# A change to a kernel

A Trainium2 kernel in raw Bass. Each change is traced through the code before it is run; then its result is given, and at the end why.

## The inputs

From the reference program:

~~~python
kernel_name = 'mk_decoder_preln_d4_seqx_r8_79ee2e'
~~~

The reference program's inputs, by name, type and shape:

~~~text
x: float32 [16, 128, 256]
ctx_1024: float32 [16, 128, 128]
fside_BxSx2_0: float32 [16, 128, 2]
mask_BxS2_bf1: bool [16, 128]
L0_attn_q_w: float32 [256, 256]
L0_attn_q_b: float32 [256]
L0_attn_k_w: float32 [256, 256]
L0_attn_k_b: float32 [256]
L0_attn_v_w: float32 [256, 256]
L0_attn_v_b: float32 [256]
L0_attn_o_w: float32 [256, 256]
L0_attn_o_b: float32 [256]
L0_xattn_Wq: float32 [256, 256]
L0_xattn_Wkv: float32 [128, 512]
L0_xattn_Wout: float32 [256, 256]
L0_xattn_bout: float32 [256]
L0_ffn_lut: float32 [16]
L0_ffn_gate_idx: int32 [688, 256]
L0_ffn_up_idx: int32 [688, 256]
L0_ffn_down_idx: int32 [256, 688]
L1_attn_Wq: float32 [256, 256]
L1_attn_bq: float32 [256]
L1_attn_Wk: float32 [256, 64]
L1_attn_bk: float32 [64]
L1_attn_Wv: float32 [256, 64]
L1_attn_bv: float32 [64]
L1_attn_Wo: float32 [64, 256]
L1_attn_bo: float32 [256]
L1_xattn_Wq: float32 [256, 2048]
L1_xattn_Wk: float32 [128, 1024]
L1_xattn_Wv: float32 [128, 1024]
L1_xattn_Wo: float32 [2048, 256]
L1_ffn_router_w: float32 [32, 256]
L1_ffn_e_bias: float32 [32]
L1_ffn_W_gate: float32 [32, 256, 128]
L1_ffn_W_up: float32 [32, 256, 128]
L1_ffn_W_down: float32 [32, 128, 256]
L1_ffn_shared_gate: float32 [256, 256]
L1_ffn_shared_up: float32 [256, 256]
L1_ffn_shared_down: float32 [256, 256]
L2_attn_Wq: float32 [256, 256]
L2_attn_bq: float32 [256]
L2_attn_Wk: float32 [64, 256]
L2_attn_bk: float32 [64]
L2_attn_Wv: float32 [64, 256]
L2_attn_bv: float32 [64]
L2_attn_Wo: float32 [256, 256]
L2_attn_bo: float32 [256]
L2_attn_q_gain: float32 [16]
L2_xattn_Wq: float32 [256, 256]
L2_xattn_bq: float32 [256]
L2_xattn_Wk: float32 [128, 256]
L2_xattn_bk: float32 [256]
L2_xattn_Wv: float32 [128, 256]
L2_xattn_bv: float32 [256]
L2_xattn_Wkv_dca: float32 [128, 512]
L2_xattn_bkv_dca: float32 [512]
L2_xattn_qn_w: float32 [16]
L2_xattn_qn_b: float32 [16]
L2_xattn_kn_w: float32 [16]
L2_xattn_kn_b: float32 [16]
L2_xattn_kn_dca_w: float32 [16]
L2_xattn_kn_dca_b: float32 [16]
L2_xattn_Wo: float32 [256, 256]
L2_xattn_bo: float32 [256]
L2_ffn_w_router: float32 [256, 8]
L2_ffn_w1: float32 [8, 256, 176]
L2_ffn_w2: float32 [8, 176, 256]
L2_ffn_w3: float32 [8, 256, 176]
L2_ffn_ws1: float32 [256, 352]
L2_ffn_ws2: float32 [352, 256]
L2_ffn_ws3: float32 [256, 352]
L3_attn_w_qkv: float32 [6144, 256]
L3_attn_w_out: float32 [256, 2048]
L3_xattn_Wq: float32 [256, 2048]
L3_xattn_Wk: float32 [128, 2048]
L3_xattn_Wv: float32 [128, 2048]
L3_xattn_Wo: float32 [2048, 256]
L3_xattn_gq: float32 [128]
L3_xattn_gk: float32 [128]
L3_ffn_router_weight: float32 [16, 256]
L3_ffn_e_bias: float32 [16]
L3_ffn_w_up: float32 [16, 256, 128]
L3_ffn_w_down: float32 [16, 128, 256]
L3_ffn_shared_up: float32 [256, 512]
L3_ffn_shared_down: float32 [512, 256]
~~~

## The kernel

This version passes the check below. Parts that the changes do not touch are left out, as marked.

~~~python
from contextlib import ExitStack
import numpy as np
import concourse.bass as bass
from concourse import mybir
ALU = mybir.AluOpType
ACT = mybir.ActivationFunctionType
# ... lines 7 to 12 stand in the diff
D = 256
KD = D // P
DCTX = 128
GRP = 4
NG = NB // GRP
LN_EPS = 1e-5
# ... lines 19 to 24 stand in the diff
def held(eng, sem, value):
    if not isinstance(value, int) or value > SPARE:
        eng.wait_ge(sem, value)
def pick(ap, i):
    return ap[:, bass.ds(i, 1)]
class Layer:
    def __init__(self, nc, name):
        self.nc, self.name, self.stack, self.sems = nc, name, ExitStack(), []
    def __enter__(self):
        return self
    def sb(self, name, shape, dtype=F32):
        return self.stack.enter_context(self.nc.sbuf_tensor(f"{self.name}_{name}", shape, dtype))
    def sem(self, name):
        s = self.nc.alloc_semaphore(f"{self.name}_{name}")
        self.sems.append(s)
        return s
    def __exit__(self, *exc):
        if exc[0] is None:
            self.nc.clear_and_free_semaphores(self.sems)
            self.nc.all_engine_barrier()
        self.stack.close()
        return False
class Core:
    def __init__(self, nc, ctx, consts):
        self.nc = nc
        sb = lambda n, s, d=F32: ctx.enter_context(nc.sbuf_tensor(n, s, d))
        self.x = sb("x_res", [P, NB, D])
        self.ident = sb("ident", [P, P])
        self.ones = sb("ones", [P, P])
        self.minus_half = sb("minus_half", [P, 32])
        self.far = sb("far", [P, 16384])
        self.near = sb("near", [P, 12288])
        self.arrived = {}
        self.bank = [ctx.enter_context(nc.psum_tensor(f"bank{i}", [P, 512], F32)) for i in range(8)]
def claim(nc, core, arena, at, name, parts):
    arrived = nc.alloc_semaphore(f"{name}_weights_in")
    views, todo = [], []
    for source, rows, shape in parts:
        n = int(np.prod(shape))
        flat = arena[0:rows, at:at + n]
        names = " ".join(f"d{i}" for i in range(len(shape)))
        sizes = {f"d{i}": s for i, s in enumerate(shape)}
        views.append(flat.rearrange(f"p ({names}) -> p {names}", **sizes))
        todo.append((flat, source))
        at += n
    def fetch(sp):
        for flat, source in todo:
            sp.dma_start(flat, source).then_inc(arrived, 16)
    return views, (arrived, 16 * len(parts)), fetch
def load_constants(nc, core, x_in, ident_in, prefetch=()):
    with Layer(nc, "begin") as L:
        loaded = L.sem("loaded")
        with nc.Block() as block:
            @block.sync
            def _(sp):
                sp.dma_start(core.x[:, :, :], x_in.rearrange("b p d -> p b d")).then_inc(loaded, 16)
                sp.dma_start(core.ident[:, :], ident_in).then_inc(loaded, 16)
                for fetch in prefetch:
                    fetch(sp)
                sp.wait_ge(loaded, 32)
            @block.vector
            def _(dve):
                nc.vector.memset(core.ones[:, :], 1.0)
                nc.vector.memset(core.minus_half[:, :], -0.5)
def store_result(nc, core, out):
    with Layer(nc, "end") as L:
        stored = L.sem("stored")
        with nc.Block() as block:
            @block.sync
            def _(sp):
                sp.dma_start(out.rearrange("b p d -> p b d"), core.x[:, :, :]).then_inc(stored, 16)
                sp.wait_ge(stored, 16)
def top_first(nc, dve, v, k, n, iota, work, sel):
    eq, top = work["eq"], work["top"]
    rows = v.shape[1]
    wide = [P, rows, n]
    for r in range(k):
        dve.drain()
        nc.vector.tensor_reduce(top, v, AX.X, ALU.max)
        dve.drain()
        nc.vector.tensor_tensor(eq, v, top.unsqueeze(2).to_broadcast(wide), ALU.is_equal)
# ... lines 106 to 110 left out
        nc.vector.tensor_tensor(eq, eq, top.unsqueeze(2).to_broadcast(wide), ALU.is_equal)
        dve.drain()
        if r == 0:
            nc.vector.tensor_copy(sel, eq)
        else:
            nc.vector.tensor_tensor(sel, sel, eq, ALU.add)
        nc.vector.scalar_tensor_tensor(v, eq, NEG, v, ALU.mult, ALU.add)
    dve.drain()
def ffn_layer(nc, core, name, w_in, w_down, width, act, router=None, per=1, prefetch=()):
    gated = act == "silu"
    slices = w_in.shape[0]
    halves = 2 if gated else 1
    experts = router["experts"] if router else 0
# ... lines 124 to 157 stand in the diff
            def _(sp):
                def load(n, u):
                    sp.dma_start(wi[u][:, :, :, :].rearrange("p a k w -> p (a k w)"),
                                 w_in[bass.ds(n, 1), :, :].rearrange("a p w -> (a p) w")
                                 ).then_inc(wi_loaded[u], 16)
                    sp.dma_start(wd[u][:, :], w_down[bass.ds(n, 1), :, :].rearrange("a p w -> (a p) w")
                                 ).then_inc(wd_loaded[u], 16)
                if router:
                    sp.dma_start(wr[:, :, :], router["w"].rearrange("(k p) e -> p k e", k=KD)
                                 ).then_inc(router_in, 16)
                    router["load"](sp, L, router_in)
                load(0, 0)
                load(1, 1)
                for fetch in prefetch:
                    fetch(sp)
# ... lines 173 to 224 stand in the diff
                        b = GRP * g + t
                        y = b_y[2 * (g % 2) + t // 2][:, 256 * (t % 2):256 * (t % 2) + 256]
                        last = nc.vector.scalar_tensor_tensor(
                            core.x[:, b, :], y, combine[:, b, bass.ds(n, 1)], core.x[:, b, :],
                            ALU.mult, ALU.add)
                    last.then_inc(y_added, 1)
                for u in range(2):
                    for g in range(NG):
# ... lines 233 to 279 stand in the diff
                    with act_.Fori(1, slices // 2) as i:
                        for f in range(8):
# ... lines 282 to 333 stand in the diff
                        up(4 * u + g, 0, u, g)
                        if 4 * u + g:
                            down(4 * u + g - 1, 0, u if g else 0, (g - 1) % NG)
                if slices > 2:
                    with pe.Fori(1, slices // 2) as i:
                        for u in range(2):
                            for g in range(NG):
                                up(8 * i + 4 * u + g, i, u, g)
                                if g:
                                    down(8 * i + 4 * u + g - 1, i, u, g - 1)
                                else:
                                    down(8 * i + 4 * u - 1, i - (1 - u), 1 - u, NG - 1)
                down(4 * slices - 1, slices // 2 - 1, 1, NG - 1)
def make_router(nc, core, w, bias, iotas, experts, groups, top_groups, top, scale, eps,
                placed=None, below=None, per=1):
    size = experts // groups if groups else 0
    capacity = placed is not None
    r = {"w": w, "experts": experts, "placed": placed}
    r["loads"] = 16 * (2 + (bias is not None) + (groups > 0) + (capacity > 0))
    wide = [P, NB, experts]
    def load(sp, L, router_in):
        r["iota"] = L.sb("iota", [P, NB, experts])
        sp.dma_start(r["iota"][:, :, :].rearrange("p b e -> p (b e)"), iotas[0]).then_inc(router_in, 16)
        if bias is not None:
            r["bias"] = L.sb("bias", [P, experts])
# ... lines 359 to 365 left out
    def spread(combine):
        return combine[:, :, 0:experts * per].rearrange("p b (e r) -> p b e r", r=per)
    def choose(dve, L, scores, combine, scored, picked, counted, router_in):
# ... lines 369 to 374 left out
        if bias is not None:
            nc.vector.tensor_tensor(v[:, :, :], scores[:, :, :],
                                    r["bias"][:, :].unsqueeze(1).to_broadcast(wide), ALU.add)
        else:
            nc.vector.tensor_copy(v[:, :, :], scores[:, :, :])
        if groups:
# ... lines 381 to 402 left out
            nc.vector.tensor_tensor(m, m, g3.unsqueeze(2).to_broadcast([P, NB * groups, size]), ALU.mult)
        top_first(nc, dve, v[:, :, :], top, experts, r["iota"][:, :, :],
                  {"eq": eq[:, :, :], "top": top_v[:, :]}, sel[:, :, :])
        nc.vector.tensor_tensor(v[:, :, :], sel[:, :, :], scores[:, :, :], ALU.mult)
        dve.drain()
        nc.vector.tensor_reduce(top_v[:, :], v[:, :, :], AX.X, ALU.add)
        dve.drain()
        if eps:
            nc.vector.tensor_scalar(top_v[:, :], top_v[:, :], eps, None, ALU.add)
            dve.drain()
        nc.vector.reciprocal(top_v[:, :], top_v[:, :])
        dve.drain()
        nc.vector.tensor_tensor(v[:, :, :], v[:, :, :],
                                top_v[:, :].unsqueeze(2).to_broadcast(wide), ALU.mult)
# ... lines 417 to 423 stand in the diff
        dve.wait_ge(counted, 1)
        total = [eq, L.sb("total", wide)]
        nc.vector.memset(total[0][:, 0, :], 0.0)
        nc.vector.tensor_copy(total[0][:, 1:, :], core.bank[1][:, 0:(NB - 1) * experts].rearrange(
            "p (b e) -> p b e", b=NB - 1))
        at, step = 0, 1
        while step < NB:
            dve.drain()
            a, b = total[at], total[1 - at]
            nc.vector.tensor_copy(b[:, 0:step, :], a[:, 0:step, :])
            nc.vector.tensor_tensor(b[:, step:, :], a[:, step:, :], a[:, 0:NB - step, :], ALU.add)
            at, step = 1 - at, 2 * step
        nc.vector.tensor_scalar(sel[:, :, :], sel[:, :, :], -float(NB * P), float(NB * P), ALU.mult, ALU.add)
        dve.drain()
        nc.vector.tensor_tensor(total[at][:, :, :], total[at][:, :, :],
                                core.bank[0][:, 0:NB * experts].rearrange("p (b e) -> p b e", b=NB), ALU.add)
        dve.drain()
        nc.vector.tensor_tensor(placed.places[:, :, :], total[at][:, :, :], sel[:, :, :],
                                ALU.add).then_inc(picked, 1)
    def count(pe, L, picked, counted):
        if not capacity:
            return
        pe.wait_ge(picked, 1)
        flat = r["sel"][:, :, :].rearrange("p b e -> p (b e)")
        nc.tensor.matmul(core.bank[0][:, 0:NB * experts], r["below"][:, :], flat, start=True, stop=True)
        nc.tensor.matmul(core.bank[1][:, 0:NB * experts], core.ones[:, :], flat, start=True, stop=True
                         ).then_inc(counted, 1)
# ... lines 451 to 457 stand in the diff
        self.weights = L.sb("weights", [P, NB, experts])
        self.x_hi = L.sb("x_hi", [P, NB, D], F16)
        self.x_lo = L.sb("x_lo", [P, NB, D], F16)
def placed_experts_layer(nc, core, name, w_in, w_down, placed, experts, capacity, tables):
    G = 4
    K_UP, K_DOWN = 1, 2
    with Layer(nc, name) as L:
        sb, sem = L.sb, L.sem
        two = lambda n, shape, t=F32: [sb(f"{n}{u}", shape, t) for u in range(2)]
        w_at = lambda u: core.far[:, 1024 * u:1024 * u + 512].rearrange("p (a k w) -> p a k w", a=2, k=KD)
        wi = [w_at(u) for u in range(2)]
        wd = [core.far[:, 1024 * u + 512:1024 * u + 512 + D] for u in range(2)]
        place_iota = sb("place_iota", [P, capacity])
        token_iota = sb("token_iota", [P, NB * P], F16)
        w16 = sb("w16", [P, NB, experts, 2], F16)
        sel = two("sel", [P, NB, capacity], F16)
        facts = two("facts", [P, NB, 3], F16)
# ... lines 475 to 479 left out
        y_hi, y_lo = (sb(n, [capacity, G, D], F16) for n in ("y_hi", "y_lo"))
        back = sb("back", [capacity, G, NB * P], F16)
        b_x, b_h, b_y, b_out = core.bank[0:2], core.bank[2:4], core.bank[4:6], core.bank[6:8]
        tables_in, begun = sem("tables_in"), sem("begun")
        wi_loaded = [sem(f"wi_loaded{u}") for u in range(2)]
        wd_loaded = [sem(f"wd_loaded{u}") for u in range(2)]
        (sel_ready, fetched, xT_kept, gu_made, s_ready, h_ready, y_made, weight_ready, y_ready, hi_ready,
         back_ready, out_made, out_added) = (sem(n) for n in (
             "sel_ready", "fetched", "xT_kept", "gu_made", "s_ready", "h_ready", "y_made", "weight_ready",
             "y_ready", "hi_ready", "back_ready", "out_made", "out_added"))
        def done(eng, signal, k):
            if not (isinstance(k, int) and k < 0):
                eng.wait_ge(signal, k + 1)
        def item(e, k):
            return None if isinstance(e, int) and not 0 <= e - k < experts else e - k
        def run(eng, slot):
            for e in range(2 * G):
                slot(e, e % G, e // G)
            with eng.Fori(2, experts // G - 1) as i:
# ... lines 499 to 504 left out
        with nc.Block() as block:
            @block.sync
            def _(sp):
# ... lines 508 to 511 left out
                def load(e, u):
                    sp.dma_start(wi[u].rearrange("p a k w -> p (a k w)"),
                                 w_in[bass.ds(e, 1), :, :].rearrange("a p w -> (a p) w")
                                 ).then_inc(wi_loaded[u], 16)
                    sp.dma_start(wd[u], w_down[bass.ds(e, 1), :, :].rearrange("a p w -> (a p) w")
                                 ).then_inc(wd_loaded[u], 16)
# ... lines 518 to 524 left out
            def _(pe):
                def fetch(e, u):
# ... lines 527 to 534 left out
                    at = KD * capacity
# ... lines 536 to 539 left out
                def up(e, u, i):
                    pe.wait_ge(wi_loaded[u], 16 * (i + 1))
# ... lines 542 to 548 left out
                    last.then_inc(gu_made, 1)
                def down(e, u, i):
                    pe.wait_ge(wd_loaded[u], 16 * (i + 1))
                    done(pe, h_ready, e)
                    done(pe, y_ready, e - 2)
                    nc.tensor.matmul(b_y[u][0:capacity, 0:D], h[u][:, :], wd[u], start=True, stop=True
                                     ).then_inc(y_made, 1)
                def give_back(e):
# ... lines 557 to 559 left out
                    for t in range(n):
# ... lines 561 to 564 left out
                        for m in range(2):
                            for q in range(G):
                                for i, part in enumerate((y_hi, y_lo)):
                                    at = P * (2 * t + m)
# ... lines 569 to 587 left out
            def _(dve):
# ... lines 589 to 603 left out
                def hidden(e, u):
                    done(dve, s_ready, e)
                    done(dve, y_made, e - 2)
                    nc.vector.tensor_tensor(h[u][:, :], s[:, :], b_h[u][:, capacity:2 * capacity], ALU.mult
                                            ).then_inc(h_ready, 1)
# ... lines 609 to 637 left out
            def _(act):
# ... lines 639 to 645 left out
                def silu(e, u):
                    done(act, gu_made, e)
                    done(act, h_ready, e - 1)
                    nc.scalar.activation(s[:, :], b_h[u][:, 0:capacity], ACT.Silu).then_inc(s_ready, 1)
                def weigh(e, u, j):
# ... lines 651 to 656 left out
                    nc.scalar.copy(y_hi[:, j, :], y[:, :]).then_inc(hi_ready, 1)
# ... lines 658 to 686 left out
class Norm:
    def __init__(self, nc, core, L, bank):
        self.nc, self.core, self.bank = nc, core, bank
        self.stats = L.sb("ln_stats", [P, 6])
        self.mv = [L.sb(f"ln_mv{u}", [P, 2]) for u in range(2)]
        self.var = L.sb("ln_var", [P, 1])
        self.rstd = L.sb("ln_rstd", [P, 1])
        self.xn = L.sb("ln_xn", [P, D])
        self.xnT = [L.sb(f"ln_xnT{u}", [P, KD, P]) for u in range(2)]
        self.var_ready, self.rstd_ready = L.sem("ln_var_ready"), L.sem("ln_rstd_ready")
        self.xn_ready, self.turned, self.kept = L.sem("xn_ready"), L.sem("xn_turned"), L.sem("xnT_kept")
    def prime_pe(self, pe):
        pe.sem_inc(self.turned, SPARE)
    def prime_act(self, act):
        act.sem_inc(self.kept, SPARE)
    def moments(self, dve, b):
# ... lines 703 to 705 left out
        mv = self.mv[0]
        nc.vector.bn_aggr(mv[:, :], self.stats[:, :])
        dve.drain()
        nc.vector.tensor_scalar(self.var[:, :], mv[:, 1:2], LN_EPS, None, ALU.add
                                ).then_inc(self.var_ready, 1)
    def rsqrt(self, pool, b):
        pool.wait_ge(self.var_ready, b + 1)
        self.nc.gpsimd.tensor_tensor(self.rstd[:, :], self.var[:, :], self.core.minus_half[:, 0:1],
                                     ALU.pow).then_inc(self.rstd_ready, 1)
    def normalise(self, dve, b):
        dve.wait_ge(self.rstd_ready, b + 1)
        dve.wait_ge(self.turned, nth(b - 1))
        self.nc.vector.tensor_scalar(self.xn[:, :], pick(self.core.x[:, :, :], b), self.mv[0][:, 0:1],
                                     self.rstd[:, 0:1], ALU.subtract, ALU.mult).then_inc(self.xn_ready, 1)
    def turn(self, pe, b):
# ... lines 721 to 725 left out
        last.then_inc(self.turned, 1)
    def keep(self, act, b, u, users):
        act.wait_ge(self.turned, nth(b))
        for sem, value in users:
            act.wait_ge(sem, value)
        self.nc.scalar.copy(self.xnT[u][:, :, :].rearrange("p k t -> p (k t)"), self.bank[:, 0:D]
                            ).then_inc(self.kept, 1)
def wide_attention_layer(nc, core, name, wq, wk, wv, wo, loaded, kv_heads, prep, scale, ctxT=None,
                         tables=None, mask=None, prefetch=()):
    HC = 4
    NC = 4
    KC = kv_heads // NC
    K_PROJ, K_S, K_P, K_O = NC, NC + 1, NC + 3, NC + 4
    with Layer(nc, name) as L:
        sb, sem = L.sb, L.sem
        b_q, b_k, b_v, b_s, b_p, b_o, b_y, b_t = core.bank
# ... lines 742 to 757 left out
        if mask is not None:
# ... lines 759 to 761 left out
            mask_set = sem("mask_set")
            mrow_b = [sb(f"mrow_b{u}", [1, HC, P], BF16) for u in range(2)]
            mcol_b = [sb(f"mcol_b{u}", [P, 1]) for u in range(2)]
        if ctxT is not None:
            cT = two("cT", P)
            ctx_in = [sem(f"ctx_in{u}") for u in range(2)]
        tables_in, tables_done = sem("tables_in"), sem("tables_done")
        n_tables = 0
        (q_made, k_made, v_made, q_parts, k_parts, sq_ready, ss_ready, rr_ready, k_ready, q_turned, turned,
         qT_kept, kT_kept, v_kept, s_made, d_ready, e_ready, sum_ready, p_ready, p_turned, pT_kept,
         o_made, oT_kept, y_made, y_added) = (sem(n) for n in (
# ... lines 773 to 777 left out
        with nc.Block() as block:
            @block.sync
            def _(sp):
# ... lines 781 to 803 left out
            def _(pe):
                norm.prime_pe(pe)
                for s in (v_made, k_made, turned, s_made, p_turned, o_made):
                    pe.sem_inc(s, SPARE)
                pe.wait_ge(loaded[0], loaded[1])
# ... lines 809 to 817 left out
                def project_out(it):
                    b, u, c, f = it
                    pe.wait_ge(oT_kept, nth(f))
                    if c == 0:
                        pe.wait_ge(y_added, nth(b - 1))
# ... lines 823 to 826 left out
                    if c == NC - 1:
                        last.then_inc(y_made, 1)
# ... lines 829 to 838 left out
                def turn_k(it):
# ... lines 840 to 844 left out
                    last.then_inc(turned, 1)
                def heads_out(it):
# ... lines 847 to 850 left out
                    for j in range(HC):
                        at = P * (j * KC // HC)
# ... lines 853 to 855 left out
                def scores(it):
# ... lines 857 to 865 left out
                    for j in range(HC):
                        at = P * (j * KC // HC)
# ... lines 868 to 952 left out
            def _(dve):
                for s in (d_ready, oT_kept, y_added, ss_ready):
                    dve.sem_inc(s, SPARE)
# ... lines 956 to 963 left out
                def residual(it):
                    b, u, c, f = it
                    dve.wait_ge(y_made, b + 1)
                    xb = pick(core.x[:, :, :], b).rearrange("p a d -> p (a d)")
                    nc.vector.tensor_tensor(xb, b_y[:, 0:D], xb, ALU.add).then_inc(y_added, 1)
# ... lines 969 to 986 left out
                def rotate(made, bank, a, b_, parts, it):
                    b, u, c, f = it
                    dve.wait_ge(made, f + 1 if made is q_made else nth(f))
# ... lines 990 to 1007 left out
                def scale_qk(it):
                    b, u, c, f = it
                    dve.wait_ge(rr_ready, f + 1)
                    dve.wait_ge(turned, nth(f - 1))
# ... lines 1012 to 1045 left out
            def _(act):
                norm.prime_act(act)
                for s in (pT_kept, qT_kept, kT_kept, v_kept):
                    act.sem_inc(s, SPARE)
                act.wait_ge(tables_done, 1)
                def keep_probs(it):
# ... lines 1052 to 1054 left out
                    nc.scalar.copy(pT[:, :], b_p[:, :]).then_inc(pT_kept, 1)
                def keep_q(it, made, value):
# ... lines 1057 to 1059 left out
                    bank = b_q if prep == "direct" else b_t
# ... lines 1061 to 1063 left out
                    else:
                        nc.scalar.copy(qT[c % 2][:, :], bank[:, :]).then_inc(qT_kept, 1)
                def keep_k(it, made):
# ... lines 1067 to 1069 left out
                    bank = b_k if prep == "direct" else b_t
                    nc.scalar.copy(kT[c % 2][:, :], bank[:, 0:KC * P]).then_inc(kT_kept, 1)
                def keep_v(it):
# ... lines 1073 to 1075 left out
                    if mask is not None:
                        if c == 0:
                            act.wait_ge(mask_set, b + 1)
                        nc.scalar.activation(v[c][:, :], b_v[:, 0:KC * P], ACT.Copy,
                                             scale=mcol_b[u][:, 0:1]).then_inc(v_kept, 1)
                    else:
                        nc.scalar.copy(v[c][:, :], b_v[:, 0:KC * P]).then_inc(v_kept, 1)
# ... lines 1083 to 1116 left out
            def _(pool):
                def add_parts(it):
                    b, u, c, f = it
                    pool.wait_ge(turned, nth(f - 1))
# ... lines 1121 to 1147 left out
def small_attention_layer(nc, core, name, weights, loaded, kind, scale, tables, ctxT=None, prefetch=()):
    HC = 4
    HD = {"axial": 8}.get(kind, 16)
    H = {"axial": 32, "summed": 4}.get(kind, 16)
    NC = H // HC
    R = HC * HD
    NF = -(-H * HD // P)
    F = H * HD // NF
    causal = kind in ("summed", "grouped")
    split = kind == "split"
    W = (HD + 1) * (2 if split else 1)
# ... lines 1159 to 1165 left out
    with Layer(nc, name) as L:
        sb, sem = L.sb, L.sem
# ... lines 1168 to 1184 left out
        if ctxT is not None:
            cT = [sb(f"cT{u}", [P, P]) for u in range(2)]
            ctx_in = [sem(f"ctx_in{u}") for u in range(2)]
# ... lines 1188 to 1193 left out
        if kind == "axial":
            rot = sb("rot", [P, D])
            sin_t, cos_t, turns = (sb(n, [P, NB, HD]) for n in ("sin_t", "cos_t", "turns"))
            whole, angles_ready = sb("whole", [P, NB, HD], I32), sem("angles_ready")
# ... lines 1198 to 1206 left out
        tables_in, tables_done, ctx_zeroed = sem("tables_in"), sem("tables_done"), sem("ctx_zeroed")
        (q_made, kv_made, qk_ready, qk_turned, qT_kept, kX_kept, v_kept, s_made, d_ready, e_ready, p_turned,
         pT_kept, o_made, o_kept, o_turned, oT_kept, y_made, y_kept, ss_ready, rr_ready) = (sem(n) for n in (
# ... lines 1210 to 1215 left out
        with nc.Block() as block:
            @block.sync
            def _(sp):
# ... lines 1219 to 1244 left out
            def _(pe):
                norm.prime_pe(pe)
                for s in (kv_made, qk_turned, s_made, p_turned, o_made, o_turned, y_made):
                    pe.sem_inc(s, SPARE)
                pe.wait_ge(loaded[0], loaded[1])
                pe.wait_ge(tables_done, 1)
                def project(b, u):
# ... lines 1252 to 1256 left out
                    if ctxT is not None:
                        last.then_inc(q_made, 1)
                        pe.wait_ge(ctx_in[u], (32 if split else 16) * (b // 2 + 1))
# ... lines 1260 to 1264 left out
                def turn_qk(b, u):
# ... lines 1266 to 1268 left out
                    for i, src in enumerate((q_tok, k_tok)):
                        for k in range(NF):
                            at = 2 * P * i + P * k
# ... lines 1272 to 1274 left out
                def scores(it):
# ... lines 1276 to 1284 left out
                    at, k = R * c % F, R * c // F
# ... lines 1286 to 1296 left out
                def heads_out(it):
# ... lines 1298 to 1303 left out
                    for j in range(HC):
                        at = W * (HC * c + j)
# ... lines 1306 to 1316 left out
                def project_out(b, u):
# ... lines 1318 to 1321 left out
                    last.then_inc(y_made, 1)
# ... lines 1323 to 1343 left out
            def _(dve):
                for s in (d_ready, kX_kept, v_kept, o_kept, y_kept, qk_ready, ss_ready):
                    dve.sem_inc(s, SPARE)
# ... lines 1347 to 1389 left out
                if split:
                    for u in range(2):
                        for i in range(2):
                            at = (HD + 1) * (i + 1) - 1
# ... lines 1394 to 1456 left out
                def grouped(b, u, second):
# ... lines 1458 to 1473 left out
                    for i in range(2):
                        lo, hi = 8 * i, 8 * i + 8
# ... lines 1476 to 1533 left out
                def values_split(b, u):
                    held(dve, o_made, nth(NC * (b - 2) + NC - 1))
                    src = v_raw[:, :].rearrange("p (h d) -> p h d", h=H)
                    for i in range(2):
                        at = (HD + 1) * i
# ... lines 1539 to 1580 left out
                def residual(b, u):
                    dve.drain()
                    dve.wait_ge(y_made, nth(b))
# ... lines 1584 to 1614 left out
            def _(act):
# ... lines 1616 to 1620 left out
                for s in (qT_kept, pT_kept, oT_kept):
                    act.sem_inc(s, SPARE)
# ... lines 1623 to 1633 left out
                def keep_probs(it):
# ... lines 1635 to 1638 left out
                    nc.scalar.copy(pT[i][:, :, :].rearrange("p h k -> p (h k)"), b_p[:, :]).then_inc(pT_kept, 1)
                def keep_oT(b, u):
                    act.wait_ge(o_turned, nth(b))
                    act.wait_ge(y_made, nth(b - 1))
# ... lines 1643 to 1663 left out
            def _(pool):
                def rsqrt(b):
                    pool.wait_ge(ss_ready, nth(b))
                    nc.gpsimd.tensor_tensor(rr[:, :], ss[:, :], core.minus_half[:, 0:n_rr], ALU.pow).then_inc(rr_ready, 1)
# ... lines 1668 to 1674 left out
def linear_attention_layer(nc, core, name, weights, loaded, tables, prefetch=()):
    H, HD, EPS = 16, 16, 1e-6
# ... lines 1677 to 1681 left out
    with Layer(nc, name) as L:
        sb, sem = L.sb, L.sem
        b_qk, b_v, b_x, b_t, b_kv, b_o, b_ot, b_y = core.bank
# ... lines 1685 to 1692 left out
        tables_in, tables_done = sem("tables_in"), sem("tables_done")
        (qkv_made, low_ready, e_ready, feat_ready, turned, qT_kept, kv_made, kv_kept, o_made, o_kept,
         o_turned, oT_kept, y_made, y_kept) = (sem(n) for n in (
             "qkv_made", "low_ready", "e_ready", "feat_ready", "turned", "qT_kept", "kv_made", "kv_kept",
             "o_made", "o_kept", "o_turned", "oT_kept", "y_made", "y_kept"))
        with nc.Block() as block:
            @block.sync
            def _(sp):
# ... lines 1701 to 1705 left out
            def _(pe):
                norm.prime_pe(pe)
                for s in (turned, kv_made, o_made, o_turned, y_made):
                    pe.sem_inc(s, SPARE)
                pe.wait_ge(loaded[0], loaded[1])
# ... lines 1711 to 1718 left out
                def key_value(b, u):
# ... lines 1720 to 1724 left out
                    last.then_inc(turned, 1)
# ... lines 1726 to 1744 left out
                def project_out(b, u):
# ... lines 1746 to 1750 left out
                    last.then_inc(y_made, 1)
# ... lines 1752 to 1767 left out
            def _(dve):
                for s in (low_ready, feat_ready, kv_kept, o_kept, y_kept):
                    dve.sem_inc(s, SPARE)
# ... lines 1771 to 1804 left out
                def residual(b, u):
                    dve.drain()
                    dve.wait_ge(y_made, nth(b))
# ... lines 1808 to 1827 left out
            def _(act):
                norm.prime_act(act)
                for s in (qT_kept, oT_kept):
                    act.sem_inc(s, SPARE)
                def slot(b, u, c):
                    pj, kvs, out, fin = (behind(b, u, c, k, 1) for k in (K_PROJ, K_KV, K_OUT, K_Y))
                    if fin:
                        act.wait_ge(o_turned, nth(fin[0]))
                        held(act, y_made, nth(fin[0] - 1))
                        nc.scalar.copy(oT[:, :, :].rearrange("p k t -> p (k t)"), b_ot[:, 0:D]).then_inc(oT_kept, 1)
                    if kvs:
                        act.wait_ge(turned, nth(kvs[0]))
# ... lines 1840 to 1850 left out
            def _(pool):
# ... lines 1852 to 1855 left out
def look_up_layer(nc, core, name, idx_in, idx_down, lut, w_in, w_down):
    n_in, (width, n_down) = idx_in.shape[1], idx_down.shape
    with Layer(nc, name) as L:
        sb, sem = L.sb, L.sem
        parts = []
        for n, rows, cols in (("in", P, n_in), ("down", width, n_down)):
# ... lines 1862 to 1864 left out
        loaded, decoded, stored = sem("loaded"), sem("decoded"), sem("stored")
        with nc.Block() as block:
            @block.sync
            def _(sp):
                sp.dma_start(table[:, :], lut.partition_broadcast(P)).then_inc(loaded, 16)
                for (rows, cols, i, *_), src in zip(parts, (idx_in, idx_down)):
                    sp.dma_start(i[:, :], src).then_inc(loaded, 16)
                sp.wait_ge(decoded, 1)
                (_, _, _, _, _, w1), (_, _, _, _, _, w2) = parts
                slices = w_in.shape[0]
                sp.dma_start(w_in.rearrange("s p w -> p s w"),
                             w1[:, :].rearrange("p (s w) -> p s w", s=slices)).then_inc(stored, 16)
                sp.dma_start(w_down.rearrange("s p w -> p s w"),
                             w2[:, :].rearrange("p (s w) -> p s w", s=slices)).then_inc(stored, 16)
                sp.wait_ge(stored, 32)
            @block.vector
            def _(dve):
                dve.wait_ge(loaded, 48)
# ... lines 1883 to 1986 left out
def program(nc, a, out, layers):
    with ExitStack() as ctx:
        core = Core(nc, ctx, a)
# ... lines 1990 to 2048 left out
        for name in layers:
# ... lines 2050 to 2066 left out
            elif name == "l1f":
                with Layer(nc, "l1p") as between:
                    placed = Placed(between, 32)
# ... lines 2070 to 2095 left out
~~~

## The check

Each version is built for the chip and then run in the instruction-level simulator with its race detector on. The run must end, and the outputs must be finite and agree with the reference within bounds. A version can fail by a data race, a semaphore race, a deadlock, NaN or inf, wrong values, a read of memory that it has not written, or a refusal by the build. The simulator fills memory that was never written with NaN and refuses most reads of bytes that still belong to an earlier tile.

## Change 1, to the kernel above

~~~diff
--- before.py
+++ after.py
@@ -7,6 +7,7 @@
 AX = mybir.AxisListType
 F32 = mybir.dt.float32
 BF16 = mybir.dt.bfloat16
+F16 = mybir.dt.float16
 I32 = mybir.dt.int32
 P = 128
 NB = 16
@@ -19,6 +20,8 @@
 PI = float(np.pi)
 FREQ = (1.0, 0.01)
 NEG = -1e30
+W_SCALE = 256.0
+HALVES = ((0, 0), (0, 1), (1, 0))
 SPARE = 2
 def nth(k):
     return k + 1 + SPARE
@@ -124,34 +127,45 @@
     placed = router["placed"] if router else None
     with Layer(nc, name) as L:
         sb, sem = L.sb, L.sem
+        def room(n, shape, dtype=F32):
+            if placed is None:
+                return sb(n, shape, dtype)
+            cols = int(np.prod(shape[1:])) * (2 if dtype == F16 else 4) // 4
+            flat = core.far[:, room.at:room.at + cols]
+            room.at += cols
+            names = " ".join(f"d{i}" for i in range(len(shape) - 1))
+            sizes = {f"d{i}": n for i, n in enumerate(shape[1:])}
+            return (flat.bitcast(dtype) if dtype != F32 else flat).rearrange(f"p ({names}) -> p {names}", **sizes)
+        room.at = 0
         stats = sb("stats", [P, GRP, 6])
-        mv = sb("mv", [P, GRP, 2])
-        var = sb("var", [P, GRP])
-        rstd = sb("rstd", [P, GRP])
-        xn = sb("xn", [P, GRP, D])
-        if placed is None:
-            xnT = sb("xnT", [P, KD, NB * P])
-        else:
-            xnT = core.far[:, 0:KD * NB * P].rearrange("p (k t) -> p k t", k=KD)
+        mv = sb("mv", [P, NB, 2])
+        var = sb("var", [P, NB])
+        rstd = sb("rstd", [P, NB])
+        xn = [room(f"xn{u}", [P, GRP, D]) for u in range(2)]
+        xg = [room(f"xg{u}", [P, KD, 512]) for u in range(2)]
+        xnT = [room(f"xnT{i}", [P, KD, NB * P], F16) for i in range(2)]
         wi = [sb(f"wi{u}", [P, halves, KD, width]) for u in range(2)]
         wd = [sb(f"wd{u}", [width, D]) for u in range(2)]
+        wi16 = [[sb(f"wi16{u}{i}", [P, halves, KD, width], F16) for i in range(2)] for u in range(2)]
+        wd16 = [[sb(f"wd16{u}{i}", [width, D], F16) for i in range(2)] for u in range(2)]
         s = [sb(f"s{u}", [width, 512]) for u in range(2)]
-        h = [sb(f"h{u}", [width, 512]) for u in range(2)]
+        h = sb("h", [width, 512])
+        h16 = [[sb(f"h16{u}{i}", [width, 512], F16) for i in range(2)] for u in range(2)]
         combine = sb("combine", [P, NB, slices])
         if router:
             wr = sb("wr", [P, KD, experts])
-            xg = sb("xg", [P, KD, 512])
             logits = sb("logits", [P, NB, experts])
-        b_T, b_log = core.bank[0:2], core.bank[2]
+        b_T, b_log = (core.bank[0:2], core.bank[2:4]), core.bank[4:6]
         b_g, b_u, b_y = core.bank[0:2], core.bank[2:4], core.bank[4:8]
         var_ready, rstd_ready, xn_ready = sem("var_ready"), sem("rstd_ready"), sem("xn_ready")
         turned, xnT_ready, xg_ready = sem("turned"), sem("xnT_ready"), sem("xg_ready")
+        xh_ready = sem("xh_ready")
         logits_made, logits_kept, scored = sem("logits_made"), sem("logits_kept"), sem("scored")
         combined, router_in = sem("combined"), sem("router_in")
         wi_loaded = [sem(f"wi_loaded{u}") for u in range(2)]
         wd_loaded = [sem(f"wd_loaded{u}") for u in range(2)]
-        gu_made, act_done, h_ready, y_made, y_added = (
-            sem("gu_made"), sem("act_done"), sem("h_ready"), sem("y_made"), sem("y_added"))
+        gu_made, act_done, h_made, hi_ready, h_ready, y_made, y_added, w_split = (sem(n) for n in (
+            "gu_made", "act_done", "h_made", "hi_ready", "h_ready", "y_made", "y_added", "w_split"))
         picked, counted, hi_made = sem("picked"), sem("counted"), sem("hi_made")
         with nc.Block() as block:
             @block.sync
@@ -173,52 +187,64 @@
                 if slices > 2:
                     with sp.Fori(1, slices // 2) as i:
                         for u in range(2):
-                            sp.wait_ge(y_made, nth(4 * (2 * i + u - 2) + 3))
+                            sp.wait_ge(w_split, 2 * i + u - 1)
                             load(2 * i + u, u)
             @block.vector
             def _(dve):
-                dve.sem_inc(h_ready, SPARE)
-                dve.sem_inc(y_added, SPARE)
-                dve.sem_inc(logits_kept, SPARE)
-                with dve.Fori(0, NG) as g:
+                for sm in (h_made, h_ready, y_added):
+                    dve.sem_inc(sm, SPARE)
+                for g in range(NG):
                     for t in range(GRP):
-                        nc.vector.bn_stats(stats[:, t, :], core.x[:, bass.ds(GRP * g + t, 1), :])
+                        nc.vector.bn_stats(stats[:, t, :], core.x[:, GRP * g + t, :])
                     dve.drain()
                     for t in range(GRP):
-                        nc.vector.bn_aggr(mv[:, t, :], stats[:, t, :])
-                    dve.drain()
-                    nc.vector.tensor_scalar(var[:, :], mv[:, :, 1], LN_EPS, None, ALU.add
-                                            ).then_inc(var_ready, 1)
+                        nc.vector.bn_aggr(mv[:, GRP * g + t, :], stats[:, t, :])
+                    dve.drain()
+                    nc.vector.tensor_scalar(var[:, GRP * g:GRP * g + GRP], mv[:, GRP * g:GRP * g + GRP, 1],
+                                            LN_EPS, None, ALU.add).then_inc(var_ready, 1)
+                def keep_group(g):
+                    dve.wait_ge(xh_ready, g + 1)
+                    nc.vector.tensor_tensor(xnT[1][:, :, 512 * g:512 * g + 512], xg[g % 2][:, :, :],
+                                            xnT[0][:, :, 512 * g:512 * g + 512], ALU.subtract
+                                            ).then_inc(xnT_ready, 1)
+                    if router:
+                        dve.wait_ge(logits_made, g + 1)
+                        nc.vector.tensor_copy(logits[:, GRP * g:GRP * g + GRP, :],
+                                              b_log[g % 2][:, 0:GRP * experts].rearrange("p (t e) -> p t e", t=GRP)
+                                              ).then_inc(logits_kept, 1)
+                for g in range(NG):
                     dve.wait_ge(rstd_ready, g + 1)
-                    dve.wait_ge(turned, nth(g - 1))
+                    if g >= 2:
+                        dve.wait_ge(turned, g - 1)
                     for t in range(GRP):
-                        last = nc.vector.tensor_scalar(
-                            xn[:, t, :], core.x[:, bass.ds(GRP * g + t, 1), :],
-                            mv[:, t, 0:1], rstd[:, t:t + 1], ALU.subtract, ALU.mult)
+                        b = GRP * g + t
+                        last = nc.vector.tensor_scalar(xn[g % 2][:, t, :], core.x[:, b, :], mv[:, b, 0:1],
+                                                       rstd[:, b:b + 1], ALU.subtract, ALU.mult)
                     last.then_inc(xn_ready, 1)
                     if placed:
                         dve.wait_ge(hi_made, g + 1)
-                        nc.vector.tensor_tensor(placed.x_lo[:, bass.ds(GRP * g, GRP), :], xn[:, :, :],
-                                                placed.x_hi[:, bass.ds(GRP * g, GRP), :], ALU.subtract)
+                        nc.vector.tensor_tensor(placed.x_lo[:, GRP * g:GRP * g + GRP, :], xn[g % 2][:, :, :],
+                                                placed.x_hi[:, GRP * g:GRP * g + GRP, :], ALU.subtract)
                         dve.drain()
-                    if router:
-                        dve.wait_ge(logits_made, nth(g))
-                        nc.vector.tensor_copy(logits[:, bass.ds(GRP * g, GRP), :],
-                                              b_log[:, 0:GRP * experts].rearrange("p (t e) -> p t e", t=GRP)
-                                              ).then_inc(logits_kept, 1)
-                nc.vector.memset(combine[:, :, 0 if placed else experts * per:], 1.0)
+                    if g:
+                        keep_group(g - 1)
+                keep_group(NG - 1)
+                nc.vector.memset(combine[:, :, 0 if placed else experts * per:], 1.0 / W_SCALE)
                 if router:
                     router["choose"](dve, L, logits, combine, scored, picked, counted, router_in)
                 dve.drain()
                 def hidden(f, g):
                     dve.wait_ge(act_done, nth(f))
-                    dve.wait_ge(y_made, nth(f - 2))
                     if gated:
-                        nc.vector.tensor_tensor(h[g % 2][:, :], s[g % 2][:, :], b_u[g % 2][0:width, :],
-                                                ALU.mult).then_inc(h_ready, 1)
+                        nc.vector.scalar_tensor_tensor(h[:, :], b_u[g % 2][0:width, :], 1.0 / W_SCALE,
+                                                       s[g % 2][:, :], ALU.mult, ALU.mult).then_inc(h_made, 1)
                     else:
-                        nc.vector.tensor_tensor(h[g % 2][:, :], s[g % 2][:, :], s[g % 2][:, :],
-                                                ALU.mult).then_inc(h_ready, 1)
+                        nc.vector.tensor_tensor(h[:, :], s[g % 2][:, :], s[g % 2][:, :],
+                                                ALU.mult).then_inc(h_made, 1)
+                def second_half(f, g):
+                    dve.wait_ge(hi_ready, f + 1)
+                    nc.vector.tensor_tensor(h16[g % 2][1][:, :], h[:, :], h16[g % 2][0][:, :], ALU.subtract
+                                            ).then_inc(h_ready, 1)
                 def add(f, n, g):
                     dve.wait_ge(y_made, nth(f))
                     for t in range(GRP):
@@ -233,47 +259,72 @@
                         hidden(4 * u + g, g)
                         if 4 * u + g:
                             add(4 * u + g - 1, u if g else 0, (g - 1) % NG)
+                        second_half(4 * u + g, g)
                 if slices > 2:
                     with dve.Fori(1, slices // 2) as i:
                         for u in range(2):
                             for g in range(NG):
                                 hidden(8 * i + 4 * u + g, g)
                                 add(8 * i + 4 * u + g - 1, 2 * i + u - (0 if g else 1), (g - 1) % NG)
+                                second_half(8 * i + 4 * u + g, g)
                 add(4 * slices - 1, slices - 1, NG - 1)
             @block.gpsimd
             def _(pool):
-                with pool.Fori(0, NG) as g:
+                for g in range(NG):
+                    at = slice(GRP * g, GRP * g + GRP)
                     pool.wait_ge(var_ready, g + 1)
-                    nc.gpsimd.tensor_tensor(rstd[:, :], var[:, :], core.minus_half[:, 0:GRP], ALU.pow
+                    nc.gpsimd.tensor_tensor(rstd[:, at], var[:, at], core.minus_half[:, 0:GRP], ALU.pow
                                             ).then_inc(rstd_ready, 1)
+                def split(n, i, u):
+                    if not (isinstance(n, int) and n < 2):
+                        pool.wait_ge(y_made, nth(4 * (n - 2) + 3))
+                    for loaded, w, (hi, lo) in ((wi_loaded, wi[u][:, :, :, :], [t[:, :, :, :] for t in wi16[u]]),
+                                                (wd_loaded, wd[u][:, :], [t[:, :] for t in wd16[u]])):
+                        pool.wait_ge(loaded[u], 16 * (i + 1))
+                        nc.gpsimd.tensor_scalar(w, w, W_SCALE, 1.0, ALU.mult, ALU.mult)
+                        pool.drain()
+                        nc.gpsimd.tensor_scalar(hi, w, 1.0, 1.0, ALU.mult, ALU.mult)
+                        pool.drain()
+                        nc.gpsimd.tensor_tensor(lo, w, hi, ALU.subtract)
+                    pool.drain().then_inc(w_split, 1)
+                for n in range(2):
+                    split(n, 0, n)
+                if slices > 2:
+                    with pool.Fori(1, slices // 2) as i:
+                        for u in range(2):
+                            split(2 * i + u, i, u)
             @block.scalar
             def _(act_):
                 act_.sem_inc(act_done, SPARE)
-                act_.sem_inc(xnT_ready, SPARE)
-                with act_.Fori(0, NG) as g:
+                for g in range(NG):
                     if placed:
                         act_.wait_ge(xn_ready, g + 1)
-                        nc.scalar.copy(placed.x_hi[:, bass.ds(GRP * g, GRP), :], xn[:, :, :]).then_inc(hi_made, 1)
-                    act_.wait_ge(turned, nth(g))
-                    if router:
-                        act_.wait_ge(logits_made, nth(g - 1))
-                        for k in range(KD):
-                            nc.scalar.copy(xg[:, k, :], b_T[k][:, :])
+                        nc.scalar.copy(placed.x_hi[:, GRP * g:GRP * g + GRP, :], xn[g % 2][:, :, :]
+                                       ).then_inc(hi_made, 1)
+                    act_.wait_ge(turned, g + 1)
+                    if g >= 2:
+                        act_.wait_ge(xnT_ready, g - 1)
+                        if router:
+                            act_.wait_ge(logits_made, g - 1)
                     for k in range(KD):
-                        last = nc.scalar.copy(xnT[:, k, bass.ds(512 * g, 512)], b_T[k][:, :])
-                    act_.drain().then_inc(xnT_ready, 1)
+                        nc.scalar.copy(xg[g % 2][:, k, :], b_T[g % 2][k][:, :])
+                    act_.drain().then_inc(xg_ready, 1)
+                    nc.scalar.copy(xnT[0][:, :, 512 * g:512 * g + 512], xg[g % 2][:, :, :]).then_inc(xh_ready, 1)
                 if router:
-                    act_.wait_ge(logits_kept, nth(NG - 1))
+                    act_.wait_ge(logits_kept, NG)
                     nc.scalar.activation(logits[:, :, :], logits[:, :, :], ACT.Sigmoid
                                          ).then_inc(scored, 1)
                 def activate(f, g):
                     act_.wait_ge(gu_made, nth(f))
                     if gated:
-                        nc.scalar.activation(s[g % 2][:, :], b_g[g % 2][0:width, :], ACT.Silu
-                                             ).then_inc(act_done, 1)
+                        nc.scalar.activation(s[g % 2][:, :], b_g[g % 2][0:width, :], ACT.Silu,
+                                             scale=1.0 / W_SCALE).then_inc(act_done, 1)
                     else:
-                        nc.scalar.activation(s[g % 2][:, :], b_g[g % 2][0:width, :], ACT.Relu
-                                             ).then_inc(act_done, 1)
+                        nc.scalar.activation(s[g % 2][:, :], b_g[g % 2][0:width, :], ACT.Relu,
+                                             scale=1.0 / W_SCALE).then_inc(act_done, 1)
+                    act_.wait_ge(h_made, nth(f))
+                    act_.wait_ge(y_made, nth(f - 2))
+                    nc.scalar.copy(h16[g % 2][0][:, :], h[:, :]).then_inc(hi_ready, 1)
                 for f in range(8):
                     activate(f, f % NG)
                 if slices > 2:
@@ -282,52 +333,57 @@
                             activate(8 * i + f, f % NG)
             @block.tensor
             def _(pe):
-                pe.sem_inc(turned, SPARE)
-                pe.sem_inc(logits_made, SPARE)
                 pe.sem_inc(gu_made, SPARE)
                 pe.sem_inc(y_made, SPARE)
                 if router:
                     pe.wait_ge(router_in, router["loads"])
-                with pe.Fori(0, NG) as g:
+                def make_logits(g):
+                    pe.wait_ge(xg_ready, g + 1)
+                    if g >= 2:
+                        pe.wait_ge(logits_kept, g - 1)
+                    for t in range(GRP):
+                        for k in range(KD):
+                            last = nc.tensor.matmul(b_log[g % 2][:, experts * t:experts * (t + 1)],
+                                                    xg[g % 2][:, k, P * t:P * t + P], wr[:, k, :],
+                                                    start=(k == 0), stop=(k == KD - 1))
+                    last.then_inc(logits_made, 1)
+                for g in range(NG):
                     pe.wait_ge(xn_ready, g + 1)
-                    pe.wait_ge(xnT_ready, nth(g - 1))
+                    if g >= 2:
+                        pe.wait_ge(xg_ready, g - 1)
                     for k in range(KD):
                         for t in range(GRP):
-                            last = nc.tensor.transpose(b_T[k][:, P * t:P * t + P],
-                                                       xn[:, t, P * k:P * k + P], core.ident[:, :])
+                            last = nc.tensor.transpose(b_T[g % 2][k][:, P * t:P * t + P],
+                                                       xn[g % 2][:, t, P * k:P * k + P], core.ident[:, :])
                     last.then_inc(turned, 1)
-                    if router:
-                        pe.wait_ge(xnT_ready, nth(g))
-                        pe.wait_ge(logits_kept, nth(g - 1))
-                        for t in range(GRP):
-                            for k in range(KD):
-                                last = nc.tensor.matmul(b_log[:, experts * t:experts * (t + 1)],
-                                                        xg[:, k, P * t:P * t + P], wr[:, k, :],
-                                                        start=(k == 0), stop=(k == KD - 1))
-                        last.then_inc(logits_made, 1)
-                pe.wait_ge(xnT_ready, nth(NG - 1))
+                    if router and g:
+                        make_logits(g - 1)
                 if router:
-                    pe.wait_ge(logits_kept, nth(NG - 1))
+                    make_logits(NG - 1)
+                pe.wait_ge(xnT_ready, NG)
+                if router:
+                    pe.wait_ge(logits_kept, NG)
                     router["count"](pe, L, picked, counted)
                 def up(f, i, u, g):
                     if g == 0:
-                        pe.wait_ge(wi_loaded[u], 16 * (i + 1))
-                    pe.wait_ge(h_ready, nth(f - 2))
+                        pe.wait_ge(w_split, 2 * i + u + 1)
+                    pe.wait_ge(h_made, nth(f - 2))
                     for a, bank in ((0, b_g), (1, b_u))[:halves]:
                         for k in range(KD):
-                            last = nc.tensor.matmul(bank[g % 2][0:width, :], wi[u][:, a, k, :],
-                                                    xnT[:, k, 512 * g:512 * g + 512],
-                                                    start=(k == 0), stop=(k == KD - 1))
+                            for p, q in HALVES:
+                                last = nc.tensor.matmul(bank[g % 2][0:width, :], wi16[u][p][:, a, k, :],
+                                                        xnT[q][:, k, 512 * g:512 * g + 512],
+                                                        start=(k + p + q == 0), stop=(k == KD - 1 and p == 1))
                     last.then_inc(gu_made, 1)
                 def down(f, i, u, g):
-                    if g == 0:
-                        pe.wait_ge(wd_loaded[u], 16 * (i + 1))
                     pe.wait_ge(h_ready, nth(f))
                     pe.wait_ge(y_added, nth(f - 2))
                     for t in range(GRP):
-                        last = nc.tensor.matmul(
-                            b_y[2 * (g % 2) + t // 2][:, 256 * (t % 2):256 * (t % 2) + 256],
-                            h[g % 2][:, P * t:P * t + P], wd[u][:, :], start=True, stop=True)
+                        for p, q in HALVES:
+                            last = nc.tensor.matmul(
+                                b_y[2 * (g % 2) + t // 2][:, 256 * (t % 2):256 * (t % 2) + 256],
+                                h16[g % 2][q][:, P * t:P * t + P], wd16[u][p][:, :],
+                                start=(p + q == 0), stop=(p == 1))
                     last.then_inc(y_made, 1)
                 for u in range(2):
                     for g in range(NG):
@@ -417,7 +473,7 @@
         dve.drain()
         if not capacity:
             for r_ in range(per):
-                nc.vector.tensor_scalar(spread(combine)[:, :, :, r_], v[:, :, :], scale, None, ALU.mult)
+                nc.vector.tensor_scalar(spread(combine)[:, :, :, r_], v[:, :, :], scale / W_SCALE, None, ALU.mult)
             return
         r["sel"] = sel
         nc.vector.tensor_scalar(placed.weights[:, :, :], v[:, :, :], scale, None, ALU.mult).then_inc(picked, 1)
@@ -451,7 +507,6 @@
         pe.wait_ge(picked, 2)
     r["load"], r["choose"], r["count"] = load, choose, count
     return r
-F16 = mybir.dt.float16
 class Placed:
     def __init__(self, L, experts):
         self.places = L.sb("places", [P, NB, experts])
~~~

### Trace

**Step 1. Hunks.**
- `F16` moves up; `W_SCALE` 256 and `HALVES` (0,0),(0,1),(1,0) are new.
- `room` places xn, xg and xnT in `core.far` when `placed` is set. `mv`, `var`, `rstd` cover all 16 blocks; xn, xg and xnT are pairs. `wi16`, `wd16`, `h16` are new and `h` is single. `b_T` is banks 0-1 and 2-3, `b_log` banks 4-5. New semaphores: xh_ready, h_made, hi_ready, w_split.
- SP reloads behind `w_split`.
- DVE: unrolled prologue, `keep_group`, `hidden`, `second_half`.
- Pool: sliced rstd, new `split`.
- ACT: xg, then f16 xnT[0]; `activate` also copies h to h16.
- PE: delayed `make_logits`; three f16 products in `up` and `down`.
- Router: `scale / W_SCALE`.

**Step 2. Space and views.** With `placed`, columns used in `far` are xn 2×1024, xg 2×1024 and xnT 2×(4096·2/4 = 2048), so 8192 of 16384. The old use was 4096. Whether a prefetch for this layer targets far columns 4096-8191 stands in lines left out.
Without `placed`, at width 128 and gated: core tensors take about 129 KiB, xn+xg+xnT 32, weights and halves 12, s+h+h16 10, so about 183 KiB before combine and router tables. About 208 KiB is usable. The calls of the unplaced layers are not printed, so the total is not closed here. At 32 experts each table of 2 KiB leaves room.
In `room`, the comprehension's `n` is local to it, and `room.at = 0` is set before the first call. A bitcast of `cols` fp32 gives 2·cols f16, which matches the shape.

**Step 3. Statistics.** For g=0..3, `stats` is written, drained, aggregated into `mv[:, GRP*g+t]`, drained, then turned into a var slice. `stats` for g+1 is overwritten after a drain that follows the aggregation. Pool writes its own rstd slice after `var_ready` g+1, and DVE reads it after `rstd_ready` g+1. No slice is rewritten.

**Step 4. xn and the transposes.** Can xn[0] be overwritten at g=2 while in use? DVE waits `turned` ≥ 1, so the PE reads of group 0 are done. The ACT read into x_hi ended at `hi_made` ≥ 1, which DVE had already met.
PE at g=2 writes banks 0-1 after `xg_ready` ≥ 1, which follows ACT's drain after reading them. At g=3 it needs 2, for banks 2-3. These hold.

**Step 5. xg.** ACT at g=2 overwrites xg[0] after `xnT_ready` ≥ 1 (the DVE subtraction of group 0) and, with a router, `logits_made` ≥ 1 (the PE read). Its own f16 copy of group 0 is earlier on a strict FIFO queue. The copy into xnT[0] reads xg after `act_.drain()`. `keep_group` reads both after xh_ready g+1.
b_log: make_logits(2) rewrites bank 4 after logits_kept ≥ 1, and make_logits(3) rewrites bank 5 after ≥ 2.

**Step 6. Does the prologue deadlock?** DVE g=1 writes xn[1]; with placed it needs `hi_made` 2. ACT reaches that after turned 1 and the group 0 copies, which need only PE's first transposes. DVE keep_group(0) needs logits_made 1; PE gives it after transposing group 1, whose xn_ready 2 is already posted. At g=2, ACT's wait on xnT_ready 1 and logits_made 1 is fed by those. At g=3 the needs are 2 and 2, fed by keep_group(1) and make_logits(1). The final make_logits(3) needs xg_ready 4 and logits_kept 2. There is no cycle.

**Step 7. Bank handover.** `up(0)` writes banks 0 and 2 after `xnT_ready, NG`, which implies that all ACT reads of banks 0-3 ended. `down(0)` writes banks 4-5 after logits_kept NG when there is a router. `count` writes banks 0-1, and PE then meets the printed `pe.wait_ge(picked, 2)`, posted after the DVE reads.

**Step 8. Weights.** Split 0 and 1 wait for `wi_loaded[u]` and `wd_loaded[u]` at 16, scale in place, drain, write hi, drain, write lo, drain and post w_split. The operands are SBUF, legal for GpSimd, and each core works on its own partitions, with drains between dependants.
SP load of slice 2 waits w_split ≥ 2·1+0−1 = 1, so split 0 has finished with wi[0]. Slice 3 waits 2. PE `up` at slice 2 needs 3.
Split 2 overwrites wi16[0] after y_made ≥ nth(3) = 6, meaning down(3) has completed; earlier ups precede it in PE order. down(3) is issued after up(4), which needs only w_split 2. The last slice follows the same chain. The removed wd_loaded wait in `down` is covered by w_split, because the split handles both tensors before its increment.

**Step 9. The single h.** Can hidden(f+1) write h while ACT reads h for f? DVE order is hidden(f), add(f−1), second_half(f), hidden(f+1). second_half(f) waits hi_ready f+1, posted by ACT's copy. DVE's own read precedes its write on the FIFO queue.
h is visible to second_half through h_made, then ACT, then hi_ready. h16 hi for f=2 is written after y_made ≥ nth(0) = 3, so down(0) has read it; the lo half follows hi_ready and inherits that. `down(f)` waits h_ready, after both halves.

**Step 10. PSUM and s in the loop.** up(2) waits h_made ≥ nth(0) = 3: hidden(0) followed act_done, so ACT's b_g read and DVE's b_u read are over. s[0] is rewritten only after gu_made for f=2, behind the same value. At f=0 and 1 the waits 1 and 2 are met by the priming of 2.
ACT f waits h_made f and y_made f−2. DVE add(f−1) waits down(f−1), which PE issues after up(f) and which needs h_ready f−1. Posting h_made(f) comes before that add. The order advances, also for f=8 and the final add.

**Step 11. Arithmetic.** `start=(k + p + q == 0)` is true only for the first of six products, and stop only at k=1, p=1. In `down`, start is once per t; a second t clears bits in its bank after the first group is closed, and its columns are disjoint.
The gate is scaled by 1/256 before Silu, the up product by 1/256, and wd carries 256, undone by combine at 1/256 in both the memset and the router scale. Relu is scaled before squaring. `placed.weights` keeps `scale`, correctly, since it feeds another layer. The dropped lo·lo term is about 2^-22 relative. Scaled weights stay far below the f16 limit for ordinary sizes.

**Step 12. Weighing.** No printed line gives a race or a cycle. The riskiest new access is the single `h`, shared by DVE and ACT, closed by `dve.wait_ge(hi_ready, f + 1)`. What remains open is the unplaced layers' SBUF total and any unseen use of far columns 4096-8191. The forecast is that the version passes.

Verdict before the run: it passes the check (chance of passing: 83 in 100).

### Result

The version failed with a data race.

~~~text
RaceCondition: Single-core race (core 0)
WRITE(l0f_h) without proper synchronization with prior op READ(l0f_h) which is DVE instruction #1224, but this WRITE is only synchronized with DVE instructions through #1223.
Prior Instruction I-3570 : DVE TensorTensor wait:S[l0f_hi_ready]>=1 out=[dt.float16@l0f_h1601_set:[[512, 86], [1, 512]]] in=[dt.float32@l0f_h_set:[[512, 86], [1, 512]], dt.float16@l0f_h1600_set:[[512, 86], [1, 512]]] op=AluOpType.subtract  update:S[l0f_h_ready]++1
Current Instruction I-3572 : DVE TensorScalarPtr wait:S[l0f_act_done]>=4 out=[dt.float32@l0f_h_set:[[512, 86], [1, 512]]] in=[dt.float32@bank3_set:[[512, 86], [1, 512]], 0.00390625, dt.float32@l0f_s1_set:[[512, 86], [1, 512]]] op0=AluOpType.mult reverse0=False op1=AluOpType.mult reverse1=False apply_transpose=False is_tensor_scalar_addr=False is_scalar_tensor_tensor=True is_tensor_tensor_scan=False negate_second_output=False  update:S[l0f_h_made]++1
~~~

## Trying a fix

The message names two DVE instructions on `l0f_h`: the earlier I-3570 (#1224), the `second_half(0)` subtraction, reads `h`; I-3572, the `hidden(1)` product, writes it, yet is ordered only behind DVE through #1223. Change 1 made `h` single and added that read. `hi_ready` proves that ACT's copy for group 0 ended; it comes before the subtraction and says nothing of its end. The wait `act_done` >= 4 concerns `s` and the gate bank. Step 9 relied on queue order, which is no completion. The repair must end the subtraction before the next write. A `dve.drain()` at the head of `hidden` covers both activation forms, the unrolled calls and the loop. The printed reuse of `stats`, `xn`, `xg` and `h16` already has a drain or semaphore chain.

~~~diff
--- before.py
+++ after.py
@@ -235,4 +235,5 @@
                 dve.drain()
                 def hidden(f, g):
+                    dve.drain()
                     dve.wait_ge(act_done, nth(f))
                     if gated:
~~~

Each write of `h` now follows a drain that completes the previous `second_half`, while `hi_ready` still covers ACT's read. The drain waits only for DVE instructions already issued, so it adds no cycle, no count and no space. The stop came in the first layer, so later faults may be hidden: the placed layer's use of `far` up to column 8191 rests on left-out lines, and the f16 arithmetic has not been compared yet. A pass is likely. Chance of passing: 85 in 100.

The patched version passed the check.

The run confirms that the drain cures the fault and that no later one stops the simulator; the patched version was not run on a chip. A wait in `hidden` for `h_ready` ≥ nth(f − 1), or a drain closing `second_half`, would order the same pair. "The stop came in the first layer" guesses at left-out lines: the message shows only `l0f`.

## Why change 1 failed

The rule comes from the message: a DVE write after a DVE read of the same bytes needs an ordering that covers the end of that read, and queue order does not count. Before the change `h` was a pair that only PE read, and `dve.wait_ge(y_made, nth(f - 2))` stood before each write.

Whether a chip is harmed is unclear. The Trainium skill's VectorE page measures stale same-engine reads after writes, but the hazard here is a write after a read.

The trace in hindsight. Step 9 went wrong, and step 12 rested on it. Step 12 picked the right access, the single `h`, but step 9 had closed it with "DVE's own read precedes its write on the FIFO queue". That is issue order. The line named in step 12, `dve.wait_ge(hi_ready, f + 1)`, stands before DVE's read of `h` and, of the two reads, covers only ACT's copy.

The printed code showed the gap. `second_half` ends in `.then_inc(h_ready, 1)`, and only PE's `down` waits on that. `hidden` waits only `act_done`, and PE runs `up(4 * u + g, 0, u, g)` before `down(4 * u + g - 1, ...)`. The prologue places a `dve.drain()` after the `placed.x_lo` subtraction; the loop had none until the patched version.

Step 5 leaned on queue order too, for ACT's overwrite of xg after its own f16 copy. That access is ordered by semaphores instead: the copy increments `xh_ready`, `keep_group` waits for it, and ACT then waits `xnT_ready`.

To carry over. When a change adds a read of a buffer on the engine that later overwrites it, trace a semaphore chain or drain from that reader's completion to the overwrite; a wait placed before the reader does not cover it.
